# A change to a kernel

A Trainium2 kernel in raw Bass for eight cores. Each change is traced through the code before it is run; then its result is given, and at the end why.

## The inputs

From the reference program:

~~~python
kernel_name = 'mk_recurrent_d1_jaxref_2048_3717c6'
~~~

The reference program's inputs, by name, type and shape, before any split over the cores:

~~~text
L0_attn_x: float32 [4, 4096, 2048]
L0_attn_nu_log: float32 [256]
L0_attn_theta_log: float32 [256]
L0_attn_B_re: float32 [256, 2048]
L0_attn_B_im: float32 [256, 2048]
L0_attn_C_re: float32 [2048, 256]
L0_attn_C_im: float32 [2048, 256]
L0_attn_D: float32 [2048]
L0_ffn_w_router: float32 [2048]
L0_ffn_b_router: float32 []
L0_ffn_norm1_w: float32 [2048]
L0_ffn_wv: float32 [2048, 2048]
L0_ffn_bv: float32 [2048]
L0_ffn_wo: float32 [2048, 2048]
L0_ffn_norm2_w: float32 [2048]
L0_ffn_w_gate: float32 [2048, 5632]
L0_ffn_w_up: float32 [2048, 5632]
L0_ffn_w_down: float32 [5632, 2048]
~~~

## The kernel

This version passes the check below. Parts that the changes do not touch are left out, as marked.

~~~python
import numpy as np
import contextlib
import concourse.bass as bass
import concourse.mybir as mybir
from concourse.bass_utils import run_bass_kernel_spmd
F32 = mybir.dt.float32
BF16 = mybir.dt.bfloat16
U8 = mybir.dt.uint8
AL = mybir.AluOpType
AF = mybir.ActivationFunctionType
D = 2048
NK = 16
T = 2048
TS = 1024
NSUB = 2
FFC = 44
NG = 2
NR = 5
NWT = 32 + 2 * FFC + 3 * NK
L = 512
NCH = T // L
INV_D = float(np.float32(1.0 / D))
TWOPI = float(np.float32(2 * np.pi))
PI = float(np.pi)
C_NU, C_TH, C_MAG, C_COS, C_SIN = 0, 2, 4, 6, 8
C_S1, C_S2 = 10, 12
C_SW = 14
C_GR, C_GIM = 16, 18
C_BS = 20
C_T1, C_GAM = 24, 26
C_WR, C_WI = 28, 30
STARTS = [3, 6, 9, 12, 14, 16, 19, 21]
def stream_tile(w):
    if w < 64:
        return w % 32
    return 32 + (w - 64) % (NWT - 32)
def w_p3(s, e):
    return 32 * s + e
def w_p4(s, d):
    return 32 * s + NK + d
def w_p5(s, j):
    return 64 + (NWT - 32) * s + 2 * j
def w_p6(s, d):
    return 64 + (NWT - 32) * s + 2 * FFC + 3 * d
def unit_bank(u):
    return u % 4 if u < 32 else (u - 32) % 6
def gu_pair(s, n):
    return n % 3 if s == 0 else (n + 2) % 4
def dn_bank(d):
    return 4 if d % 2 == 0 else 0
def xh_no(s, d):
    if s == 0:
        return d if d < 8 else None
    return None if 4 <= d < 10 else 8 + d if d < 4 else 2 + d
def hsq_no(s, d):
    return 32 + NK * s + d
R_START = 24
def u_units(c):
    return 3 * c if c < NCH else 3 * NCH + 2 * (c - NCH)
def build_nc():
    nc = bass.Bass("TRN2", target_bir_lowering=False)
    xT = nc.dram_tensor("xT", [D, T], F32, kind="ExternalInput")
    xNB = nc.dram_tensor("xNB", [D, T], F32, kind="ExternalInput")
    wst = nc.dram_tensor("wst", [NWT, 128, 2048], F32, kind="ExternalInput")
    Bcat = nc.dram_tensor("Bcat", [128, NK * 512], F32, kind="ExternalInput")
    vparams = nc.dram_tensor("vparams", [128, 64], F32, kind="ExternalInput")
    router_w = nc.dram_tensor("router_w", [128, 16], F32, kind="ExternalInput")
    lru_in = nc.dram_tensor("lru_in", [128, 4], F32, kind="ExternalInput")
    brouter = nc.dram_tensor("brouter", [128, 1], F32, kind="ExternalInput")
    cmask = nc.dram_tensor("cmask", [128, 1], F32, kind="ExternalInput")
    out_d = nc.dram_tensor("out", [D, T], F32, kind="ExternalOutput")
    hsp = nc.dram_tensor("hspill", [D, T], F32)
    rowsp = nc.dram_tensor("rowspill", [2 * NSUB, TS], F32)
    m_bc = nc.alloc_sbuf_tensor("m_bc", [128, T], F32)
    r_bc = nc.alloc_sbuf_tensor("r_bc", [128, T], F32)
    rr1_bc = nc.alloc_sbuf_tensor("rr1_bc", [128, T], F32)
    mask_bc = nc.alloc_sbuf_tensor("mask_bc", [128, T], U8)
    Hbf = nc.alloc_sbuf_tensor("Hbf", [128, 4 * T], BF16)
    vp = nc.alloc_sbuf_tensor("vp", [128, 64], F32)
    small = nc.alloc_sbuf_tensor("small", [128, 32], F32)
    ones_f = nc.alloc_sbuf_tensor("ones_f", [128, 128], F32)
    ones_bf = nc.alloc_sbuf_tensor("ones_bf", [128, 128], BF16)
    negones_bf = nc.alloc_sbuf_tensor("negones_bf", [128, 1], BF16)
    cmask_sb = nc.alloc_sbuf_tensor("cmask_sb", [128, 1], F32)
    br_sb = nc.alloc_sbuf_tensor("br_sb", [128, 1], F32)
    sw_sb = nc.alloc_sbuf_tensor("sw_sb", [128, 16], F32)
    tm = nc.alloc_sbuf_tensor("tm", [128, 80], F32)
    sw_t = nc.alloc_sbuf_tensor("sw_t", [128, 16], F32)
    arena = nc.alloc_sbuf_tensor("arena", [128, 164 * 256], F32)
    arena_bf = arena.ap().bitcast(BF16)
    def arF(off_kb, cols):
        return arena[:, off_kb * 256:off_kb * 256 + cols]
    def arB(off_kb, cols):
        return arena_bf[:, off_kb * 512:off_kb * 512 + cols]
    ps = [nc.alloc_psum_tensor("ps%d" % i, [128, 512], F32) for i in range(8)]
    x0 = [arF(4 * k, TS) for k in range(NK)]
    v_pl = [Hbf[:, e * TS:(e + 1) * TS] if e < 8 else arB(2 * e, TS) for e in range(NK)]
    h2_pl = [arB(32 + 2 * k, TS) for k in range(NK)]
    h1_pl = [arB(64 + 2 * k, TS) for k in range(NK)]
    ff_pl = [arB(2 * j if j < 16 else 96 + 2 * (j - 16) if j < 28 else 64 + 2 * (j - 28), TS)
             for j in range(FFC)]
    xl = [arF(o, TS) for o in (96, 100, 0, 4, 8, 12)]
    hr0 = [arF(104, TS), arF(108, TS)]
    accS = arF(104, TS)
    rowQ = arF(112, TS)
# ... lines 106 to 108 left out
    t5 = [arF(140, 512), arF(142, 512)]
# ... lines 110 to 126 left out
    es = contextlib.ExitStack()
    def sem(name):
        return es.enter_context(nc.semaphore(name))
    small_in = sem("small_in")
    x0_in = [sem("x0_in%d" % i) for i in range(NK)]
    xl_in = [sem("xl_in%d" % i) for i in range(6)]
    rt_in = [sem("rt_in0"), sem("rt_in1")]
    xh_in = [sem("xh_in%d" % i) for i in range(4)]
# ... lines 135 to 140 left out
    tm_in = sem("tm_in")
    row_out = sem("row_out")
    bc_in = sem("bc_in")
# ... lines 144 to 150 left out
    acc_rdy = sem("acc_rdy")
    st_acc = sem("st_acc")
    sm_mm = sem("sm_mm")
    m_rdy = sem("m_rdy")
    row_cp = sem("row_cp")
    tm_var = sem("tm_var")
    tm_root = sem("tm_root")
    w_sum = sem("w_sum")
    s2_mm = sem("s2_mm")
    rt_acc = sem("rt_acc")
    r_mm = sem("r_mm")
    mask_rdy = sem("mask_rdy")
    xl_sub = sem("xl_sub")
    h1_rdy = sem("h1_rdy")
    p_mm = sem("p_mm")
    p_ev = sem("p_ev")
    v_rdy = sem("v_rdy")
    hsq_rdy = sem("hsq_rdy")
    hsq_mm = sem("hsq_mm")
# ... lines 170 to 191 left out
    def smc(c, w=1):
        return small[:, c:c + w]
    def o_tile(s, d):
        if xh_no(s, d) is None:
            return x0[d] if s == 0 else xl[(2 * NK + d - 4) % 6]
        return xh[xh_no(s, d) % 4]
    def spill_sem(s, d):
        if xh_no(s, d) is None:
            return (spilled_x0, 128) if s == 0 else (spilled_xl[d - 4], 16)
        return spilled[xh_no(s, d) % 4], 16 * (xh_no(s, d) // 4 + 1)
    def tensor(E):
        def weights(w):
            E.wait_ge(w_in[w % NR], 16 * (w // NR + 1))
            return ring[w % NR]
        def square_sum(n, bank, first, last):
            E.wait_ge(hsq_rdy, n + 1)
            for q in range(2):
                mm = E.matmul(ps[bank + q][:, :], ones_bf[:, :], hsq[n % 2][:, q * 512:(q + 1) * 512],
                              start=first, stop=last)
            mm.then_inc(hsq_mm, 1)
        def x_sum(s):
            E.wait_ge(acc_rdy, s + 1)
            for q in range(2):
                E.matmul(ps[6 + q][:, :], ones_f[:, :], accS[:, q * 512:(q + 1) * 512],
                         start=True, stop=True).then_inc(sm_mm, 1)
        def u_pair(c, pr):
            buf = xc[xc_buf[c]]
            E.wait_ge(u_ev, u_units(c) + (1 if c < NCH else 0) + pr)
            for i in range(2):
                for k in range(NK):
                    if i == 0 and k % 4 == 0:
                        E.wait_ge(xc_in[xc_buf[c]][k // 4], 16 * xc_use[c])
                    p = k * 512 + (pr + 2 * i) * 128
                    mm = E.matmul(ps[6 + i][:, :], bcat[:, p:p + 128], buf[:, k * L:(k + 1) * L],
                                  start=k == 0, stop=k == NK - 1)
            mm.then_inc(u_mm, 1)
# ... lines 228 to 240 left out
        def b_sums():
            E.wait_ge(b_in, 16)
            for pl in range(4):
                for k in range(NK):
                    p = k * 512 + pl * 128
                    mm = E.matmul(ps[6][:, pl:pl + 1], bcat[:, p:p + 128], negones_bf[:, :],
                                  start=k == 0, stop=k == NK - 1)
            mm.then_inc(bs_mm, 1)
        E.wait_ge(ones_set, 1)
        for k in range(NK):
            square_sum(k, 4, k == 0, k == NK - 1)
        x_sum(0)
        for s in range(NSUB):
            for e in range(NK):
                wt = weights(w_p3(s, e))
                for q in range(2):
                    u = 64 * s + 2 * e + q
                    if u >= 4:
                        E.wait_ge(p_ev, u - 3 if s == 0 else u - 5)
                    for k in range(NK):
                        if e == 0 and q == 0:
                            E.wait_ge(h1_rdy, NK * s + k + 1)
                        mm = E.matmul(ps[unit_bank(u)][:, :], wt[:, k * 128:(k + 1) * 128],
                                      h1_pl[k][:, q * 512:(q + 1) * 512], start=k == 0, stop=k == NK - 1)
                    mm.then_inc(p_mm, 1)
                if s == 0 and e >= 1:
                    if e == 1:
                        E.wait_ge(row_cp, 1)
                    square_sum(NK + e - 1, 4, e == 1, False)
                if s == 1 and e < 2:
                    square_sum(hsq_no(0, NK - 2 + e), 6, False, e == 1)
            for d in range(NK):
                wt = weights(w_p4(s, d))
                for q in range(2):
                    u = 64 * s + 32 + 2 * d + q
                    if s == 0 and d == 0:
                        E.wait_ge(p_ev, u - 3)
                    elif s == 0 and d == 2:
                        E.wait_ge(row_cp, 2)
                    else:
                        E.wait_ge(p_ev, u - 5)
                    for e in range(NK):
                        if d == 0:
                            E.wait_ge(v_rdy, 32 * s + 2 * e + q + 1)
                        mm = E.matmul(ps[unit_bank(u)][:, :], wt[:, e * 128:(e + 1) * 128],
                                      v_pl[e][:, q * 512:(q + 1) * 512], start=e == 0, stop=e == NK - 1)
                    mm.then_inc(p_mm, 1)
                if s == 0 and d == 0:
                    square_sum(2 * NK - 1, 4, False, True)
                    x_sum(1)
                if d >= 2:
                    if d == 2 and s == 0:
                        E.wait_ge(m_rdy, 2)
                    elif d == 2:
                        E.wait_ge(rms_dve, 1)
# ... lines 296 to 379 left out
    def vector(E):
        def decay_part(step):
            E.wait_ge(act_set, [1, 2, 4, 5][step])
            if step == 0:
                E.tensor_single_scalar(smc(C_S2, 2), smc(C_S2, 2), 0.0, AL.max)
                E.drain()
                E.tensor_tensor(smc(C_MAG, 2), smc(C_S2, 2), smc(C_S1, 2), AL.add).then_inc(dve_set, 1)
            elif step == 1:
                E.tensor_tensor(smc(C_GAM, 2), smc(C_MAG, 2), smc(C_MAG, 2), AL.mult)
                E.drain()
                E.tensor_scalar(smc(C_GAM, 2), smc(C_GAM, 2), -1.0, 1.0, AL.mult, AL.add)
                E.drain()
                E.tensor_single_scalar(smc(C_GAM, 2), smc(C_GAM, 2), 0.0, AL.max).then_inc(dve_set, 1)
            elif step == 2:
                for i in range(8):
                    E.tensor_single_scalar(smc(C_S2, 2), smc(C_S1, 2), PI, AL.is_gt)
                    E.drain()
                    E.scalar_tensor_tensor(smc(C_S1, 2), smc(C_S2, 2), -TWOPI, smc(C_S1, 2), AL.mult, AL.add)
                    E.drain()
                E.sem_inc(dve_set, 1)
            else:
                E.tensor_tensor(smc(C_COS, 2), smc(C_S2, 2), smc(C_S2, 2), AL.mult)
                E.drain()
                E.tensor_scalar(smc(C_COS, 2), smc(C_COS, 2), -2.0, 1.0, AL.mult, AL.add)
                E.drain()
        def mean_of(s):
            for q in range(2):
                cc = s * TS + q * 512
                E.wait_ge(sm_mm, 2 * s + q + 1)
                mm = E.tensor_single_scalar(m_bc[:, cc:cc + 512], ps[6 + q][:, :], INV_D, AL.mult)
            mm.then_inc(m_rdy, 1)
            E.drain()
        M, Q = tm[:, 0:8], tm[:, 8:16]
        var, t0, rv = tm[:, 24:32], tm[:, 32:40], tm[:, 48:56]
        rc, rc2 = tm[:, 56:64], tm[:, 64:72]
        def token_var(s):
            E.wait_ge(tm_in, 32 * (s + 1))
            E.tensor_tensor(t0, M, M, AL.mult)
            E.drain()
            E.scalar_tensor_tensor(var, Q, INV_D, t0, AL.mult, AL.subtract)
            E.drain()
            E.tensor_single_scalar(t0, var, 1e-5, AL.add)
            E.drain()
            E.reciprocal(rc, t0)
            E.drain()
            E.tensor_tensor(rv, var, rc, AL.mult)
            E.drain()
            E.tensor_single_scalar(rv, rv, 1e-6, AL.add)
            E.drain()
            E.reciprocal(t0, rv)
            E.drain()
            E.tensor_tensor(rc2, t0, rc, AL.mult).then_inc(tm_var, 1)
        def router_acc(t):
            k, acc = t % NK, xh[2 + t // NK]
            E.wait_ge(rt_in[t % 2], 16 * (t // 2 + 1))
            if k == 0:
                E.tensor_single_scalar(acc, xh[t % 2], sw_sb[:, 0:1], AL.mult).then_inc(rt_acc, 1)
            else:
                E.scalar_tensor_tensor(acc, xh[t % 2], sw_sb[:, k:k + 1], acc, AL.mult, AL.add).then_inc(rt_acc, 1)
            E.drain()
        def router_mask(s):
# ... lines 441 to 449 left out
            for q in range(2):
                cs = slice(s * TS + q * 512, s * TS + (q + 1) * 512)
                mm = E.tensor_single_scalar(mask_bc[:, cs], pT[q], br_sb[:, 0:1], AL.is_lt)
            mm.then_inc(mask_rdy, 1)
        def h1_sub(s, k):
            if s == 0:
                E.tensor_tensor(x0[k], x0[k], m_bc[:, 0:TS], AL.subtract).then_inc(xl_sub, 1)
            else:
                n = NK + k
                E.wait_ge(xl_in[n % 6], 16 * (n // 6 + 1))
                E.tensor_tensor(xl[n % 6], xl[n % 6], m_bc[:, TS:2 * TS], AL.subtract).then_inc(xl_sub, 1)
        def rms_of(s):
            E.wait_ge(hsq_mm, hsq_no(s, NK))
            for q in range(2):
                E.tensor_scalar(rms2[s][:, q * 512:(q + 1) * 512], ps[6 + q][:, :], INV_D, 1e-6, AL.mult, AL.add)
            E.drain()
            E.reciprocal(rms2[s][:, 0:512], rms2[s][:, 0:512])
            E.reciprocal(rms2[s][:, 512:1024], rms2[s][:, 512:1024])
            E.drain().then_inc(rms_dve, 1)
        def h2_scale(s, i):
            if s == 1:
                E.wait_ge(hr_in[2], 16 * (i + 1))
                E.tensor_tensor(hr1, hr1, rms2[1], AL.mult).then_inc(h2_tt, 1)
                return
            buf = hr0[i % 2]
            src = x0[NK - 1 - i] if i < 8 else buf
            if i >= 8:
                E.wait_ge(hr_in[i % 2], 16 * ((i - 8) // 2 + 1))
            elif i >= 2:
                E.wait_ge(h2_rdy, i - 1)
            E.tensor_tensor(buf, src, rms2[0], AL.mult).then_inc(h2_tt, 1)
# ... lines 481 to 514 left out
        def chunk_turn():
            a, b, c, d = tab[:, re_end], tab[:, im_end], tab[:, re_one], tab[:, im_one]
            E.tensor_tensor(smc(C_WR, 2), a, c, AL.mult)
            E.tensor_tensor(smc(C_S1, 2), b, d, AL.mult)
            E.tensor_tensor(smc(C_WI, 2), a, d, AL.mult)
            E.tensor_tensor(smc(C_S2, 2), b, c, AL.mult)
            E.drain()
            E.tensor_tensor(smc(C_WR, 2), smc(C_WR, 2), smc(C_S1, 2), AL.subtract)
            E.tensor_tensor(smc(C_WI, 2), smc(C_WI, 2), smc(C_S2, 2), AL.add)
            E.drain()
            E.tensor_single_scalar(smc(C_WI, 2), smc(C_WI, 2), -1.0, AL.mult)
            E.drain()
        def nb_var_of(c):
            E.wait_ge(u_mm, u_units(c) + 1)
            E.tensor_single_scalar(nbm, ps[6][:, :], INV_D, AL.mult)
            E.drain()
            E.tensor_tensor(pT[0], nbm, nbm, AL.mult)
            E.drain()
            E.scalar_tensor_tensor(nbr, ps[7][:, :], INV_D, pT[0], AL.mult, AL.subtract).then_inc(u_ev, 1)
            E.drain()
            E.tensor_single_scalar(nbr, nbr, 1e-5, AL.add)
            E.drain()
            E.reciprocal(nbr, nbr)
            E.drain().then_inc(nb_var, 1)
# ... lines 539 to 551 left out
        def turn(g):
            ur, ui, cr, ci = upl[2 * g], upl[2 * g + 1], cpl[2 * g], cpl[2 * g + 1]
            E.tensor_tensor(pT[0], ur, Rre[g], AL.mult)
            E.tensor_tensor(cr, ui, Rim[g], AL.mult)
            E.tensor_tensor(pT[1], ur, Rim[g], AL.mult)
            E.tensor_tensor(ci, ui, Rre[g], AL.mult)
            E.drain()
            E.tensor_tensor(cr, pT[0], cr, AL.subtract)
            E.tensor_tensor(ci, pT[1], ci, AL.add)
            E.drain()
# ... lines 562 to 595 left out
        E.memset(ones_bf[:, :], 1.0)
        E.memset(negones_bf[:, :], -1.0)
        E.drain().then_inc(ones_set, 1)
        for k in range(NK):
            E.wait_ge(x0_in[k], 16)
            if k == 0:
                continue
            E.tensor_tensor(accS, x0[0] if k == 1 else accS, x0[k], AL.add)
            E.drain()
            if k % 2 == 1 and k < 9:
                decay_part(k // 2)
        E.sem_inc(acc_rdy, 1)
        mean_of(0)
        for k in range(NK):
            h1_sub(0, k)
            if k == 8:
                token_var(0)
        E.wait_ge(bc_in, 32)
        for s in range(NSUB):
            c0 = s * TS
            for e in range(NK):
                if s == 1 and e == 0:
                    E.wait_ge(bc_in, 64)
                for q in range(2):
                    n = 32 * s + 2 * e + q
                    u = 64 * s + 2 * e + q
                    cc = c0 + q * 512
                    E.wait_ge(p_mm, u + 1)
                    if n >= 2:
                        E.wait_ge(v_rdy, n - 1)
                    E.tensor_tensor(t5[q], ps[unit_bank(u)][:, :], rr1_bc[:, cc:cc + 512],
                                    AL.mult).then_inc(p_ev, 1)
                if s == 0:
                    E.wait_ge(xl_in[e % 6], 16 * (e // 6 + 1))
                    if e == 0:
                        E.tensor_copy(accS, xl[0]).then_inc(st_acc, 1)
                    else:
                        E.tensor_tensor(accS, accS, xl[e % 6], AL.add).then_inc(st_acc, 1)
                    E.drain()
                if s == 1 and e == 2:
                    rms_of(0)
                    E.wait_ge(rms_rdy, 1)
# ... lines 638 to 644 left out
            for d in range(NK):
                u = 64 * s + 32 + 2 * d
                if s == 0 and d == 1:
                    mean_of(1)
                xt = o_tile(s, d)
                n = xh_no(s, d)
                if s == 1 or n is not None:
                    if n is None:
                        m = 2 * NK + d - 4
                        E.wait_ge(xl_in[m % 6], 16 * (m // 6 + 1))
                    else:
                        E.wait_ge(xh_in[n % 4], 16 * (n // 4 + 1))
                    E.tensor_tensor(xt, xt, m_bc[:, c0:c0 + TS], AL.subtract)
                    E.drain()
                E.tensor_tensor(xt, xt, r_bc[:, c0:c0 + TS], AL.mult)
                E.drain()
                for q in range(2):
                    E.wait_ge(p_mm, u + q + 1)
                    E.tensor_tensor(xt[:, q * 512:(q + 1) * 512], xt[:, q * 512:(q + 1) * 512],
                                    ps[unit_bank(u + q)][:, :], AL.add).then_inc(p_ev, 1)
                if s == 0 and d >= 1:
                    h1_sub(1, d - 1)
                    if d == NK - 1:
                        h1_sub(1, d)
                    if d == 6:
                        token_var(1)
                if s == 1 and d < 4:
                    h2_scale(0, 12 + d)
                if s == 1 and d == 4:
# ... lines 674 to 759 left out
    def scalar(E):
        def decay_part(step):
            if step == 0:
                E.activation(smc(C_S1, 2), smc(C_NU, 2), AF.Abs)
                E.drain()
                E.activation(smc(C_S1, 2), smc(C_S1, 2), AF.Exp, bias=0.0, scale=-1.0)
                E.drain()
                E.activation(smc(C_S1, 2), smc(C_S1, 2), AF.Ln, bias=1.0, scale=1.0)
                E.copy(smc(C_S2, 2), smc(C_NU, 2))
                E.drain().then_inc(act_set, 1)
            elif step == 1:
                E.wait_ge(dve_set, 1)
                E.activation(smc(C_MAG, 2), smc(C_MAG, 2), AF.Exp, bias=0.0, scale=1.0)
                E.drain()
                E.activation(smc(C_MAG, 2), smc(C_MAG, 2), AF.Exp, bias=0.0, scale=-1.0).then_inc(act_set, 1)
                E.activation(smc(C_TH, 2), smc(C_TH, 2), AF.Exp, bias=0.0, scale=1.0)
                E.drain()
            elif step == 2:
                E.wait_ge(dve_set, 2)
                E.activation(smc(C_GAM, 2), smc(C_GAM, 2), AF.Sqrt, bias=0.0, scale=1.0).then_inc(act_set, 1)
                E.copy(smc(C_S1, 2), smc(C_TH, 2)).then_inc(act_set, 1)
            else:
                E.wait_ge(dve_set, 3)
                E.activation(smc(C_SIN, 2), smc(C_S1, 2), AF.Sin, bias=0.0, scale=1.0)
                E.activation(smc(C_S2, 2), smc(C_S1, 2), AF.Sin, bias=0.0, scale=0.5)
                E.drain().then_inc(act_set, 1)
        def square(n, src):
            if n >= 2:
                E.wait_ge(hsq_mm, n - 1)
            E.activation(hsq[n % 2], src, AF.Square, bias=0.0, scale=1.0).then_inc(hsq_rdy, 1)
        def rows_out(row, bank):
            E.copy(row[0:1, 0:512], ps[bank][0:1, :])
            E.copy(row[0:1, 512:1024], ps[bank + 1][0:1, :]).then_inc(row_cp, 1)
        def token_root(s):
            E.wait_ge(tm_var, s + 1)
            E.activation(tm[:, 56:72], tm[:, 56:72], AF.Sqrt, bias=0.0, scale=1.0).then_inc(tm_root, 1)
        def h1_scale(s, k):
            E.wait_ge(xl_sub, NK * s + k + 1)
            if s == 1:
                E.wait_ge(p_mm, 32)
            E.activation(h1_pl[k], x0[k] if s == 0 else xl[(NK + k) % 6], AF.Identity, bias=0.0,
                         scale=vp[:, 16 + k:16 + k + 1]).then_inc(h1_rdy, 1)
        def hr_load(s, i):
            if s == 0:
                k = NK - 1 - i
                E.wait_ge(*spill_sem(0, k))
                E.wait_ge(h2_rdy, i - 1)
                E.dma_start(out=hr0[i % 2], in_=hsp[k * 128:(k + 1) * 128, 0:TS]).then_inc(hr_in[i % 2], 16)
            else:
                E.wait_ge(*spill_sem(1, i))
                E.wait_ge(h2_rdy, NK + i)
                E.dma_start(out=hr1, in_=hsp[i * 128:(i + 1) * 128, TS:2 * TS]).then_inc(hr_in[2], 16)
        def h2_cast(s, i):
            n = NK * s + i
            k = NK - 1 - i if s == 0 else i
            if s == 0 and i == 0:
                E.wait_ge(spilled_x0, 128)
            E.wait_ge(h2_tt, n + 1)
            E.activation(h2_pl[k], hr0[i % 2] if s == 0 else hr1, AF.Identity, bias=0.0,
                         scale=vp[:, 32 + k:32 + k + 1]).then_inc(h2_rdy, 1)
        def nb_square(c, k):
            n = NK * c + k
            buf = xc[xc_buf[c]]
            if k % 4 == 0:
                E.wait_ge(xc_in[xc_buf[c]][k // 4], 16 * xc_use[c])
            if k >= 8:
                E.wait_ge(nsq_mm, (NK - 1) * c + k - 7)
            elif c >= 1:
                E.wait_ge(u_mm, u_units(c - 1) + 1)
            E.activation(sqr[k % 8], buf[:, k * L:(k + 1) * L], AF.Square, bias=0.0, scale=1.0).then_inc(nsq_rdy, 1)
        E.wait_ge(small_in, 80)
        for k in range(NK):
            if k % 2 == 0 and k < 8:
                decay_part(k // 2)
            E.wait_ge(x0_in[k], 16)
            square(k, x0[k])
        E.wait_ge(hsq_mm, NK)
        rows_out(rowQ, 4)
        for k in range(NK):
            h1_scale(0, k)
            if k == 10:
                token_root(0)
        for s in range(NSUB):
            for e in range(NK):
                for q in range(2):
                    u = 64 * s + 2 * e + q
                    E.wait_ge(p_ev, u + 1)
                    E.activation(v_pl[e][:, q * 512:(q + 1) * 512], t5[q], AF.Identity,
                                 bias=vp[:, 48 + e:48 + e + 1], scale=1.0).then_inc(v_rdy, 1)
                if s == 0:
                    E.wait_ge(xl_in[e % 6], 16 * (e // 6 + 1))
                    square(NK + e, xl[e % 6])
                if s == 1 and e == 2:
                    E.wait_ge(rms_dve, 1)
                    E.activation(rms2[0], rms2[0], AF.Sqrt, bias=0.0, scale=1.0).then_inc(rms_rdy, 1)
# ... lines 855 to 858 left out
            for d in range(NK):
# ... lines 860 to 864 left out
                if s == 0 and d >= 1:
                    h1_scale(1, d - 1)
                    if d == NK - 1:
                        h1_scale(1, d)
                    if d == 7:
                        token_root(1)
                if s == 1 and d < 4:
                    h2_cast(0, 12 + d)
                    if d < 2:
# ... lines 874 to 910 left out
    def sync(E):
        def rows_of(t, k, s):
            return t[k * 128:(k + 1) * 128, s * TS:(s + 1) * TS]
        def xl_load(n):
            if n >= NK + 6:
                E.wait_ge(h1_rdy, n - 5)
            elif n >= 6:
                E.wait_ge(st_acc, n - 5)
                E.wait_ge(hsq_rdy, NK + n - 5)
            elif n >= 2:
                E.wait_ge(h1_rdy, NK)
            E.dma_start(out=xl[n % 6], in_=rows_of(xT, n % NK if n < 2 * NK else n - 2 * NK + 4, 1)
                        ).then_inc(xl_in[n % 6], 16)
        def xh_load(s, d):
            n = xh_no(s, d)
            if n >= 4:
                prev = [(t, k) for t in range(2) for k in range(NK) if xh_no(t, k) == n - 4][0]
                E.wait_ge(spilled[n % 4], 16 * (n // 4))
                E.wait_ge(hsq_rdy, hsq_no(*prev) + 1)
            E.dma_start(out=xh[n % 4], in_=rows_of(xT, d, s)).then_inc(xh_in[n % 4], 16)
        def to_tokens(s):
            E.wait_ge(m_rdy, s + 1)
            E.wait_ge(row_cp, s + 1)
            E.dma_start(out=tm[:, 0:8], in_=m_bc[0:1, s * TS:(s + 1) * TS]).then_inc(tm_in, 16)
            E.dma_start(out=tm[:, 8:16], in_=rowQ[0:1, :]).then_inc(tm_in, 16)
        def to_rows(s):
            E.wait_ge(tm_root, s + 1)
            for i in range(2):
                E.dma_start(out=rowsp[2 * s + i].rearrange("(p j) -> p j", j=8),
                            in_=tm[:, 56 + 8 * i:64 + 8 * i]).then_inc(row_out, 16)
            E.wait_ge(row_out, 32 * (s + 1))
            cs = slice(s * TS, (s + 1) * TS)
            E.dma_start(out=rr1_bc[:, cs], in_=rowsp[2 * s + 1:2 * s + 2, :].broadcast_to([128, TS])
                        ).then_inc(bc_in, 16)
            E.dma_start(out=r_bc[:, cs], in_=rowsp[2 * s:2 * s + 1, :].broadcast_to([128, TS])
                        ).then_inc(bc_in, 16)
        E.dma_start(out=vp[:, :], in_=vparams.ap()).then_inc(small_in, 16)
        E.dma_start(out=small[:, 0:4], in_=lru_in.ap()).then_inc(small_in, 16)
        E.dma_start(out=sw_sb[:, :], in_=router_w.ap()).then_inc(small_in, 16)
        E.dma_start(out=br_sb[:, :], in_=brouter.ap()).then_inc(small_in, 16)
        E.dma_start(out=cmask_sb[:, :], in_=cmask.ap()).then_inc(small_in, 16)
        for k in range(NK):
            E.dma_start(out=x0[k], in_=rows_of(xT, k, 0)).then_inc(x0_in[k], 16)
        for n in range(2):
            xl_load(n)
        for d in range(3):
            xh_load(0, d)
        to_tokens(0)
        to_rows(0)
        for n in range(2, NK + 6):
            xl_load(n)
        for s in range(NSUB):
            for d in range(NK):
# ... lines 964 to 971 left out
                if s == 1 or d < 8:
                    E.wait_ge(p_ev, 64 * s + 32 + 2 * d + 2)
                    E.dma_start(out=rows_of(hsp, d, s), in_=o_tile(s, d)).then_inc(spill_sem(s, d)[0], 16)
                if s == 0 and d == 4:
                    to_tokens(1)
                if s == 0 and d == 9:
                    to_rows(1)
                if s == 0 and 1 <= d < NK - 5:
                    xl_load(NK + d + 5)
            if s == 0:
# ... lines 982 to 986 left out
        def x6_load(s, d):
            if NK * s + d >= 2:
                E.wait_ge(ep_done, 2 * (NK * s + d - 2) + 2)
            E.dma_start(out=xh[d % 2], in_=rows_of(xT, d, s)).then_inc(x6_in[d % 2], 16)
        def h6_load(s, d):
            n = NK * s + d
            if n >= 2:
                E.wait_ge(stored[d % 2], 16 * (n // 2))
            E.dma_start(out=xh[2 + d % 2], in_=rows_of(hsp, d, s)).then_inc(h6_in[d % 2], 16)
# ... lines 996 to 1017 left out
    def gpsimd(E):
        def b_load():
            E.wait_ge(p_mm, 96)
            E.dma_start(out=bcat, in_=Bcat.ap()).then_inc(b_in, 16)
        def chunk_load(c):
# ... lines 1023 to 1038 left out
            for i in range(4):
                E.dma_start(out=buf[:, 4 * i:4 * i + 4, :],
                            in_=src[:, 4 * i:4 * i + 4, cc:cc + L]).then_inc(xc_in[xc_buf[c]][i], 16)
        for w in range(64 + 2 * (NWT - 32)):
            if w >= NR:
                used = w - NR
                i = (used - 64) % (NWT - 32)
                s = (used - 64) // (NWT - 32)
# ... lines 1047 to 1071 left out
_CACHE = {}
# ... lines 1073 to 1096 left out
    def col16(v):
        return np.ascontiguousarray(np.asarray(v, f32).reshape(NK, 128).T)
    vparams = np.zeros((128, 64), f32)
# ... lines 1100 to 1117 left out
        m.update(xT=xs, xNB=xnb, cmask=cm)
        in_maps.append(m)
    return in_maps
def kernel(**inputs):
    in_maps = _pack_inputs(inputs)
    if "nc" not in _CACHE:
        _CACHE["nc"] = build_nc()
    nc = _CACHE["nc"]
    res = run_bass_kernel_spmd(nc, in_maps, core_ids=list(range(8)))
    out = np.empty((4, 4096, D), np.float32)
    for c in range(8):
        b, half = c // 2, c % 2
        out[b, half * T:(half + 1) * T, :] = res.results[c]["out"].T
    return out
~~~

## The check

Each version is built for the chip and then run in the instruction-level simulator with its race detector on. The run must end, and the outputs must be finite and agree with the reference within bounds. A version can fail by a data race, a semaphore race, a deadlock, NaN or inf, wrong values, a read of memory that it has not written, or a refusal by the build. The simulator fills memory that was never written with NaN and refuses most reads of bytes that still belong to an earlier tile.

## Change 1, to the kernel above

~~~diff
--- before.py
+++ after.py
@@ -43,7 +43,21 @@
 def w_p6(s, d):
     return 64 + (NWT - 32) * s + 2 * FFC + 3 * d
 def unit_bank(u):
-    return u % 4 if u < 32 else (u - 32) % 6
+    if u < 7:
+        return [0, 1, 2, 3, 6, 4, 5][u]
+    return [0, 1, 2, 3, 6][(u - 7) % 5] if u < 32 else (u - 32) % 6
+def unit_ahead(u):
+    return max(w for w in range(u) if unit_bank(w) == unit_bank(u))
+DVE_CAST = [2, 5, 8, 11, 14]
+NCA = NK - len(DVE_CAST)
+def act_casts(k):
+    return k + 1 - dve_casts(k)
+def dve_casts(k):
+    return len([t for t in DVE_CAST if t <= k])
+def st_tiles(e):
+    if e < 3:
+        return []
+    return [e - 3] if e < 13 else [2 * e - 16, 2 * e - 15]
 def gu_pair(s, n):
     return n % 3 if s == 0 else (n + 2) % 4
 def dn_bank(d):
@@ -70,7 +84,7 @@
     cmask = nc.dram_tensor("cmask", [128, 1], F32, kind="ExternalInput")
     out_d = nc.dram_tensor("out", [D, T], F32, kind="ExternalOutput")
     hsp = nc.dram_tensor("hspill", [D, T], F32)
-    rowsp = nc.dram_tensor("rowspill", [2 * NSUB, TS], F32)
+    rowsp = nc.dram_tensor("rowspill", [2, TS], F32)
     m_bc = nc.alloc_sbuf_tensor("m_bc", [128, T], F32)
     r_bc = nc.alloc_sbuf_tensor("r_bc", [128, T], F32)
     rr1_bc = nc.alloc_sbuf_tensor("rr1_bc", [128, T], F32)
@@ -86,6 +100,8 @@
     sw_sb = nc.alloc_sbuf_tensor("sw_sb", [128, 16], F32)
     tm = nc.alloc_sbuf_tensor("tm", [128, 80], F32)
     sw_t = nc.alloc_sbuf_tensor("sw_t", [128, 16], F32)
+    w1n = tm.ap().bitcast(BF16)[:, 112:112 + 2 * NK]
+    cpair, negc = tm[:, 24:26], tm[:, 0:NK]
     arena = nc.alloc_sbuf_tensor("arena", [128, 164 * 256], F32)
     arena_bf = arena.ap().bitcast(BF16)
     def arF(off_kb, cols):
@@ -127,6 +143,7 @@
     es = contextlib.ExitStack()
     def sem(name):
         return es.enter_context(nc.semaphore(name))
+    vp_in = sem("vp_in")
     small_in = sem("small_in")
     x0_in = [sem("x0_in%d" % i) for i in range(NK)]
     xl_in = [sem("xl_in%d" % i) for i in range(6)]
@@ -155,6 +172,14 @@
     row_cp = sem("row_cp")
     tm_var = sem("tm_var")
     tm_root = sem("tm_root")
+    w1_set = sem("w1_set")
+    c_mm = sem("c_mm")
+    c_rd = sem("c_rd")
+    var_rdy = sem("var_rdy")
+    rr_dve = sem("rr_dve")
+    rr_rdy = sem("rr_rdy")
+    r_dve = sem("r_dve")
+    r_rdy = sem("r_rdy")
     w_sum = sem("w_sum")
     s2_mm = sem("s2_mm")
     rt_acc = sem("rt_acc")
@@ -162,6 +187,7 @@
     mask_rdy = sem("mask_rdy")
     xl_sub = sem("xl_sub")
     h1_rdy = sem("h1_rdy")
+    h1_dve = sem("h1_dve")
     p_mm = sem("p_mm")
     p_ev = sem("p_ev")
     v_rdy = sem("v_rdy")
@@ -246,39 +272,64 @@
                     mm = E.matmul(ps[6][:, pl:pl + 1], bcat[:, p:p + 128], negones_bf[:, :],
                                   start=k == 0, stop=k == NK - 1)
             mm.then_inc(bs_mm, 1)
+        def c_sum(e, wt):
+            for k in range(NK):
+                mm = E.matmul(ps[7][:, 2 * e:2 * e + 2], wt[:, k * 128:(k + 1) * 128], w1n[:, 2 * k:2 * k + 2],
+                              start=k == 0, stop=k == NK - 1)
+            mm.then_inc(c_mm, 1)
         E.wait_ge(ones_set, 1)
+        E.wait_ge(w1_set, 1)
+        first = [weights(w_p3(0, e)) for e in range(2)]
+        for e in range(2):
+            c_sum(e, first[e])
         for k in range(NK):
+            if k in DVE_CAST:
+                E.wait_ge(h1_dve, dve_casts(k))
+            else:
+                E.wait_ge(h1_rdy, act_casts(k))
+            for u in range(4):
+                mm = E.matmul(ps[unit_bank(u)][:, :], first[u // 2][:, k * 128:(k + 1) * 128],
+                              h1_pl[k][:, u % 2 * 512:(u % 2 + 1) * 512], start=k == 0, stop=k == NK - 1)
+                if k == NK - 1:
+                    mm.then_inc(p_mm, 1)
             square_sum(k, 4, k == 0, k == NK - 1)
+        E.wait_ge(c_rd, 2)
         x_sum(0)
         for s in range(NSUB):
-            for e in range(NK):
+            for e in range(2 if s == 0 else 0, NK):
                 wt = weights(w_p3(s, e))
+                if s == 0:
+                    if e == 2:
+                        E.wait_ge(m_rdy, 1)
+                    E.wait_ge(c_rd, e)
+                    c_sum(e, wt)
                 for q in range(2):
                     u = 64 * s + 2 * e + q
-                    if u >= 4:
-                        E.wait_ge(p_ev, u - 3 if s == 0 else u - 5)
+                    if u in (5, 6):
+                        E.wait_ge(var_rdy, u - 4)
+                    elif u >= 7:
+                        E.wait_ge(p_ev, unit_ahead(u) + 1)
                     for k in range(NK):
-                        if e == 0 and q == 0:
-                            E.wait_ge(h1_rdy, NK * s + k + 1)
+                        if s == 1 and e == 0 and q == 0:
+                            E.wait_ge(h1_rdy, NCA + k + 1)
                         mm = E.matmul(ps[unit_bank(u)][:, :], wt[:, k * 128:(k + 1) * 128],
                                       h1_pl[k][:, q * 512:(q + 1) * 512], start=k == 0, stop=k == NK - 1)
                     mm.then_inc(p_mm, 1)
-                if s == 0 and e >= 1:
-                    if e == 1:
-                        E.wait_ge(row_cp, 1)
-                    square_sum(NK + e - 1, 4, e == 1, False)
+                if s == 0 and e >= 4:
+                    for t in st_tiles(e - 1):
+                        if t == 0:
+                            E.wait_ge(p_ev, 7)
+                        square_sum(NK + t, 4, t == 0, False)
                 if s == 1 and e < 2:
                     square_sum(hsq_no(0, NK - 2 + e), 6, False, e == 1)
             for d in range(NK):
                 wt = weights(w_p4(s, d))
                 for q in range(2):
                     u = 64 * s + 32 + 2 * d + q
-                    if s == 0 and d == 0:
-                        E.wait_ge(p_ev, u - 3)
-                    elif s == 0 and d == 2:
-                        E.wait_ge(row_cp, 2)
+                    if s == 0 and d == 2:
+                        E.wait_ge(row_cp, 1)
                     else:
-                        E.wait_ge(p_ev, u - 5)
+                        E.wait_ge(p_ev, unit_ahead(u) + 1)
                     for e in range(NK):
                         if d == 0:
                             E.wait_ge(v_rdy, 32 * s + 2 * e + q + 1)
@@ -286,7 +337,9 @@
                                       v_pl[e][:, q * 512:(q + 1) * 512], start=e == 0, stop=e == NK - 1)
                     mm.then_inc(p_mm, 1)
                 if s == 0 and d == 0:
+                    square_sum(2 * NK - 2, 4, False, False)
                     square_sum(2 * NK - 1, 4, False, True)
+                    E.wait_ge(p_ev, 32)
                     x_sum(1)
                 if d >= 2:
                     if d == 2 and s == 0:
@@ -409,11 +462,38 @@
                 mm = E.tensor_single_scalar(m_bc[:, cc:cc + 512], ps[6 + q][:, :], INV_D, AL.mult)
             mm.then_inc(m_rdy, 1)
             E.drain()
+        def norms_of_first():
+            for q in range(2):
+                cs = slice(q * 512, (q + 1) * 512)
+                E.tensor_tensor(rowQ[:, cs], m_bc[:, cs], m_bc[:, cs], AL.mult)
+                E.drain()
+                if q == 0:
+                    E.wait_ge(hsq_mm, NK)
+                E.scalar_tensor_tensor(r_bc[:, cs], ps[4 + q][:, :], INV_D, rowQ[:, cs],
+                                       AL.mult, AL.subtract).then_inc(var_rdy, 1)
+                E.drain()
+                E.tensor_scalar(rr1_bc[:, cs], r_bc[:, cs], 1.0 + 1e-6, 1e-11, AL.mult, AL.add)
+                E.drain()
+                E.reciprocal(rr1_bc[:, cs], rr1_bc[:, cs]).then_inc(rr_dve, 1)
+        def scale_of_first():
+            for q in range(2):
+                cs = slice(q * 512, (q + 1) * 512)
+                E.tensor_single_scalar(r_bc[:, cs], r_bc[:, cs], 1e-5, AL.add)
+            E.drain()
+            for q in range(2):
+                cs = slice(q * 512, (q + 1) * 512)
+                E.reciprocal(r_bc[:, cs], r_bc[:, cs]).then_inc(r_dve, 1)
+        def c_read(e):
+            E.wait_ge(c_mm, max(e + 1, 2))
+            E.tensor_copy(cpair, ps[7][:, 2 * e:2 * e + 2]).then_inc(c_rd, 1)
+            E.drain()
+            E.tensor_tensor(negc[:, e:e + 1], cpair[:, 0:1], cpair[:, 1:2], AL.add)
+            E.drain()
         M, Q = tm[:, 0:8], tm[:, 8:16]
         var, t0, rv = tm[:, 24:32], tm[:, 32:40], tm[:, 48:56]
         rc, rc2 = tm[:, 56:64], tm[:, 64:72]
-        def token_var(s):
-            E.wait_ge(tm_in, 32 * (s + 1))
+        def token_var():
+            E.wait_ge(tm_in, 32)
             E.tensor_tensor(t0, M, M, AL.mult)
             E.drain()
             E.scalar_tensor_tensor(var, Q, INV_D, t0, AL.mult, AL.subtract)
@@ -451,13 +531,10 @@
                 cs = slice(s * TS + q * 512, s * TS + (q + 1) * 512)
                 mm = E.tensor_single_scalar(mask_bc[:, cs], pT[q], br_sb[:, 0:1], AL.is_lt)
             mm.then_inc(mask_rdy, 1)
-        def h1_sub(s, k):
-            if s == 0:
-                E.tensor_tensor(x0[k], x0[k], m_bc[:, 0:TS], AL.subtract).then_inc(xl_sub, 1)
-            else:
-                n = NK + k
-                E.wait_ge(xl_in[n % 6], 16 * (n // 6 + 1))
-                E.tensor_tensor(xl[n % 6], xl[n % 6], m_bc[:, TS:2 * TS], AL.subtract).then_inc(xl_sub, 1)
+        def h1_sub(k):
+            n = NK + k
+            E.wait_ge(xl_in[n % 6], 16 * (n // 6 + 1))
+            E.tensor_tensor(xl[n % 6], xl[n % 6], m_bc[:, TS:2 * TS], AL.subtract).then_inc(xl_sub, 1)
         def rms_of(s):
             E.wait_ge(hsq_mm, hsq_no(s, NK))
             for q in range(2):
@@ -596,26 +673,30 @@
         E.memset(ones_bf[:, :], 1.0)
         E.memset(negones_bf[:, :], -1.0)
         E.drain().then_inc(ones_set, 1)
+        E.wait_ge(vp_in, 16)
+        E.tensor_single_scalar(w1n[:, 0:2 * NK:2], vp[:, 16:32], -1.0, AL.mult)
+        E.drain()
+        E.scalar_tensor_tensor(w1n[:, 1:2 * NK:2], vp[:, 16:32], -1.0, w1n[:, 0:2 * NK:2], AL.mult, AL.subtract)
+        E.drain().then_inc(w1_set, 1)
         for k in range(NK):
             E.wait_ge(x0_in[k], 16)
-            if k == 0:
-                continue
-            E.tensor_tensor(accS, x0[0] if k == 1 else accS, x0[k], AL.add)
-            E.drain()
-            if k % 2 == 1 and k < 9:
-                decay_part(k // 2)
+            if k in DVE_CAST:
+                E.tensor_single_scalar(h1_pl[k], x0[k], vp[:, 16 + k:17 + k], AL.mult).then_inc(h1_dve, 1)
+            if k >= 1:
+                E.tensor_tensor(accS, x0[0] if k == 1 else accS, x0[k], AL.add)
+                E.drain()
         E.sem_inc(acc_rdy, 1)
+        for e in range(2):
+            c_read(e)
         mean_of(0)
-        for k in range(NK):
-            h1_sub(0, k)
-            if k == 8:
-                token_var(0)
-        E.wait_ge(bc_in, 32)
+        norms_of_first()
         for s in range(NSUB):
             c0 = s * TS
             for e in range(NK):
                 if s == 1 and e == 0:
-                    E.wait_ge(bc_in, 64)
+                    E.wait_ge(bc_in, 32)
+                if s == 0 and e >= 2:
+                    c_read(e)
                 for q in range(2):
                     n = 32 * s + 2 * e + q
                     u = 64 * s + 2 * e + q
@@ -623,15 +704,28 @@
                     E.wait_ge(p_mm, u + 1)
                     if n >= 2:
                         E.wait_ge(v_rdy, n - 1)
-                    E.tensor_tensor(t5[q], ps[unit_bank(u)][:, :], rr1_bc[:, cc:cc + 512],
-                                    AL.mult).then_inc(p_ev, 1)
+                    if s == 0:
+                        E.scalar_tensor_tensor(t5[q], m_bc[:, cc:cc + 512], negc[:, e:e + 1],
+                                               ps[unit_bank(u)][:, :], AL.mult, AL.add)
+                        E.drain()
+                        if e == 0:
+                            E.wait_ge(rr_rdy, q + 1)
+                        E.tensor_tensor(t5[q], t5[q], rr1_bc[:, cc:cc + 512], AL.mult).then_inc(p_ev, 1)
+                    else:
+                        E.tensor_tensor(t5[q], ps[unit_bank(u)][:, :], rr1_bc[:, cc:cc + 512],
+                                        AL.mult).then_inc(p_ev, 1)
                 if s == 0:
-                    E.wait_ge(xl_in[e % 6], 16 * (e // 6 + 1))
-                    if e == 0:
-                        E.tensor_copy(accS, xl[0]).then_inc(st_acc, 1)
-                    else:
-                        E.tensor_tensor(accS, accS, xl[e % 6], AL.add).then_inc(st_acc, 1)
-                    E.drain()
+                    for t in st_tiles(e):
+                        E.wait_ge(xl_in[t % 6], 16 * (t // 6 + 1))
+                        if t == 0:
+                            E.tensor_copy(accS, xl[0]).then_inc(st_acc, 1)
+                        else:
+                            E.tensor_tensor(accS, accS, xl[t % 6], AL.add).then_inc(st_acc, 1)
+                        E.drain()
+                    if e == 4:
+                        scale_of_first()
+                    if e in (6, 8, 10, 12):
+                        decay_part(e // 2 - 3)
                 if s == 1 and e == 2:
                     rms_of(0)
                     E.wait_ge(rms_rdy, 1)
@@ -648,14 +742,15 @@
                     mean_of(1)
                 xt = o_tile(s, d)
                 n = xh_no(s, d)
-                if s == 1 or n is not None:
-                    if n is None:
-                        m = 2 * NK + d - 4
-                        E.wait_ge(xl_in[m % 6], 16 * (m // 6 + 1))
-                    else:
-                        E.wait_ge(xh_in[n % 4], 16 * (n // 4 + 1))
-                    E.tensor_tensor(xt, xt, m_bc[:, c0:c0 + TS], AL.subtract)
-                    E.drain()
+                if s == 0 and d == 0:
+                    E.wait_ge(r_rdy, 2)
+                if n is not None:
+                    E.wait_ge(xh_in[n % 4], 16 * (n // 4 + 1))
+                elif s == 1:
+                    m = 2 * NK + d - 4
+                    E.wait_ge(xl_in[m % 6], 16 * (m // 6 + 1))
+                E.tensor_tensor(xt, xt, m_bc[:, c0:c0 + TS], AL.subtract)
+                E.drain()
                 E.tensor_tensor(xt, xt, r_bc[:, c0:c0 + TS], AL.mult)
                 E.drain()
                 for q in range(2):
@@ -663,11 +758,11 @@
                     E.tensor_tensor(xt[:, q * 512:(q + 1) * 512], xt[:, q * 512:(q + 1) * 512],
                                     ps[unit_bank(u + q)][:, :], AL.add).then_inc(p_ev, 1)
                 if s == 0 and d >= 1:
-                    h1_sub(1, d - 1)
+                    h1_sub(d - 1)
                     if d == NK - 1:
-                        h1_sub(1, d)
+                        h1_sub(d)
                     if d == 6:
-                        token_var(1)
+                        token_var()
                 if s == 1 and d < 4:
                     h2_scale(0, 12 + d)
                 if s == 1 and d == 4:
@@ -790,12 +885,12 @@
         def rows_out(row, bank):
             E.copy(row[0:1, 0:512], ps[bank][0:1, :])
             E.copy(row[0:1, 512:1024], ps[bank + 1][0:1, :]).then_inc(row_cp, 1)
-        def token_root(s):
-            E.wait_ge(tm_var, s + 1)
+        def token_root():
+            E.wait_ge(tm_var, 1)
             E.activation(tm[:, 56:72], tm[:, 56:72], AF.Sqrt, bias=0.0, scale=1.0).then_inc(tm_root, 1)
         def h1_scale(s, k):
-            E.wait_ge(xl_sub, NK * s + k + 1)
             if s == 1:
+                E.wait_ge(xl_sub, k + 1)
                 E.wait_ge(p_mm, 32)
             E.activation(h1_pl[k], x0[k] if s == 0 else xl[(NK + k) % 6], AF.Identity, bias=0.0,
                          scale=vp[:, 16 + k:16 + k + 1]).then_inc(h1_rdy, 1)
@@ -827,18 +922,16 @@
             elif c >= 1:
                 E.wait_ge(u_mm, u_units(c - 1) + 1)
             E.activation(sqr[k % 8], buf[:, k * L:(k + 1) * L], AF.Square, bias=0.0, scale=1.0).then_inc(nsq_rdy, 1)
-        E.wait_ge(small_in, 80)
+        E.wait_ge(vp_in, 16)
         for k in range(NK):
-            if k % 2 == 0 and k < 8:
-                decay_part(k // 2)
             E.wait_ge(x0_in[k], 16)
+            if k not in DVE_CAST:
+                h1_scale(0, k)
             square(k, x0[k])
-        E.wait_ge(hsq_mm, NK)
-        rows_out(rowQ, 4)
-        for k in range(NK):
-            h1_scale(0, k)
-            if k == 10:
-                token_root(0)
+        for q in range(2):
+            cs = slice(q * 512, (q + 1) * 512)
+            E.wait_ge(rr_dve, q + 1)
+            E.activation(rr1_bc[:, cs], rr1_bc[:, cs], AF.Sqrt, bias=0.0, scale=1.0).then_inc(rr_rdy, 1)
         for s in range(NSUB):
             for e in range(NK):
                 for q in range(2):
@@ -847,8 +940,17 @@
                     E.activation(v_pl[e][:, q * 512:(q + 1) * 512], t5[q], AF.Identity,
                                  bias=vp[:, 48 + e:48 + e + 1], scale=1.0).then_inc(v_rdy, 1)
                 if s == 0:
-                    E.wait_ge(xl_in[e % 6], 16 * (e // 6 + 1))
-                    square(NK + e, xl[e % 6])
+                    for t in st_tiles(e):
+                        E.wait_ge(xl_in[t % 6], 16 * (t // 6 + 1))
+                        square(NK + t, xl[t % 6])
+                    if e == 5:
+                        for q in range(2):
+                            cs = slice(q * 512, (q + 1) * 512)
+                            E.wait_ge(r_dve, q + 1)
+                            E.activation(r_bc[:, cs], r_bc[:, cs], AF.Sqrt, bias=0.0, scale=1.0).then_inc(r_rdy, 1)
+                        E.wait_ge(small_in, 64)
+                    if e in (6, 8, 10, 12):
+                        decay_part(e // 2 - 3)
                 if s == 1 and e == 2:
                     E.wait_ge(rms_dve, 1)
                     E.activation(rms2[0], rms2[0], AF.Sqrt, bias=0.0, scale=1.0).then_inc(rms_rdy, 1)
@@ -867,7 +969,7 @@
                     if d == NK - 1:
                         h1_scale(1, d)
                     if d == 7:
-                        token_root(1)
+                        token_root()
                 if s == 1 and d < 4:
                     h2_cast(0, 12 + d)
                     if d < 2:
@@ -913,12 +1015,15 @@
             return t[k * 128:(k + 1) * 128, s * TS:(s + 1) * TS]
         def xl_load(n):
             if n >= NK + 6:
-                E.wait_ge(h1_rdy, n - 5)
+                E.wait_ge(h1_rdy, NCA + n - 5 - NK)
             elif n >= 6:
                 E.wait_ge(st_acc, n - 5)
                 E.wait_ge(hsq_rdy, NK + n - 5)
             elif n >= 2:
-                E.wait_ge(h1_rdy, NK)
+                E.wait_ge(h1_rdy, act_casts(NK - 1))
+                E.wait_ge(h1_dve, dve_casts(NK - 1))
+                E.wait_ge(hsq_rdy, NK)
+                E.wait_ge(acc_rdy, 1)
             E.dma_start(out=xl[n % 6], in_=rows_of(xT, n % NK if n < 2 * NK else n - 2 * NK + 4, 1)
                         ).then_inc(xl_in[n % 6], 16)
         def xh_load(s, d):
@@ -928,35 +1033,30 @@
                 E.wait_ge(spilled[n % 4], 16 * (n // 4))
                 E.wait_ge(hsq_rdy, hsq_no(*prev) + 1)
             E.dma_start(out=xh[n % 4], in_=rows_of(xT, d, s)).then_inc(xh_in[n % 4], 16)
-        def to_tokens(s):
-            E.wait_ge(m_rdy, s + 1)
-            E.wait_ge(row_cp, s + 1)
-            E.dma_start(out=tm[:, 0:8], in_=m_bc[0:1, s * TS:(s + 1) * TS]).then_inc(tm_in, 16)
+        def to_tokens():
+            E.wait_ge(m_rdy, 2)
+            E.wait_ge(row_cp, 1)
+            E.dma_start(out=tm[:, 0:8], in_=m_bc[0:1, TS:2 * TS]).then_inc(tm_in, 16)
             E.dma_start(out=tm[:, 8:16], in_=rowQ[0:1, :]).then_inc(tm_in, 16)
-        def to_rows(s):
-            E.wait_ge(tm_root, s + 1)
+        def to_rows():
+            E.wait_ge(tm_root, 1)
             for i in range(2):
-                E.dma_start(out=rowsp[2 * s + i].rearrange("(p j) -> p j", j=8),
+                E.dma_start(out=rowsp[i].rearrange("(p j) -> p j", j=8),
                             in_=tm[:, 56 + 8 * i:64 + 8 * i]).then_inc(row_out, 16)
-            E.wait_ge(row_out, 32 * (s + 1))
-            cs = slice(s * TS, (s + 1) * TS)
-            E.dma_start(out=rr1_bc[:, cs], in_=rowsp[2 * s + 1:2 * s + 2, :].broadcast_to([128, TS])
-                        ).then_inc(bc_in, 16)
-            E.dma_start(out=r_bc[:, cs], in_=rowsp[2 * s:2 * s + 1, :].broadcast_to([128, TS])
-                        ).then_inc(bc_in, 16)
-        E.dma_start(out=vp[:, :], in_=vparams.ap()).then_inc(small_in, 16)
+            E.wait_ge(row_out, 32)
+            E.dma_start(out=rr1_bc[:, TS:2 * TS], in_=rowsp[1:2, :].broadcast_to([128, TS])).then_inc(bc_in, 16)
+            E.dma_start(out=r_bc[:, TS:2 * TS], in_=rowsp[0:1, :].broadcast_to([128, TS])).then_inc(bc_in, 16)
+        E.dma_start(out=vp[:, :], in_=vparams.ap()).then_inc(vp_in, 16)
+        for k in range(NK):
+            E.dma_start(out=x0[k], in_=rows_of(xT, k, 0)).then_inc(x0_in[k], 16)
+        for n in range(2):
+            xl_load(n)
         E.dma_start(out=small[:, 0:4], in_=lru_in.ap()).then_inc(small_in, 16)
         E.dma_start(out=sw_sb[:, :], in_=router_w.ap()).then_inc(small_in, 16)
         E.dma_start(out=br_sb[:, :], in_=brouter.ap()).then_inc(small_in, 16)
         E.dma_start(out=cmask_sb[:, :], in_=cmask.ap()).then_inc(small_in, 16)
-        for k in range(NK):
-            E.dma_start(out=x0[k], in_=rows_of(xT, k, 0)).then_inc(x0_in[k], 16)
-        for n in range(2):
-            xl_load(n)
         for d in range(3):
             xh_load(0, d)
-        to_tokens(0)
-        to_rows(0)
         for n in range(2, NK + 6):
             xl_load(n)
         for s in range(NSUB):
@@ -973,9 +1073,9 @@
                     E.wait_ge(p_ev, 64 * s + 32 + 2 * d + 2)
                     E.dma_start(out=rows_of(hsp, d, s), in_=o_tile(s, d)).then_inc(spill_sem(s, d)[0], 16)
                 if s == 0 and d == 4:
-                    to_tokens(1)
+                    to_tokens()
                 if s == 0 and d == 9:
-                    to_rows(1)
+                    to_rows()
                 if s == 0 and 1 <= d < NK - 5:
                     xl_load(NK + d + 5)
             if s == 0:
@@ -1040,6 +1140,8 @@
                 E.dma_start(out=buf[:, 4 * i:4 * i + 4, :],
                             in_=src[:, 4 * i:4 * i + 4, cc:cc + L]).then_inc(xc_in[xc_buf[c]][i], 16)
         for w in range(64 + 2 * (NWT - 32)):
+            if 2 <= w < NR:
+                E.wait_ge(x0_in[4 * w - 1], 16)
             if w >= NR:
                 used = w - NR
                 i = (used - 64) % (NWT - 32)
~~~

### Trace

1. Hunks in order.
- `unit_bank`: units 0–6 get banks 0,1,2,3,6,4,5; units 7–31 cycle 0,1,2,3,6. New `unit_ahead`, `DVE_CAST`, cast counts, `st_tiles`.
- `rowsp` shrinks to 2 rows. `w1n` (bf16 view of `tm` columns 56–71), `cpair` (24–25) and `negc` (0–15) alias `tm`.
- New semaphores `vp_in`, `w1_set`, `c_mm`, `c_rd`, `var_rdy`, `rr_*`, `r_*`, `h1_dve`.
- TensorE: `c_sum` into `ps[7]`, units 0–3 interleaved with the first squares, new bank waits, second-half squares moved.
- VectorE: `norms_of_first`, `scale_of_first`, `c_read`; casts of five tiles; half 0 no longer subtracts the mean from `x0` up front; `decay_part` moves to e = 6, 8, 10, 12.
- ScalarE: raw casts, square roots in place, moved squares and decay.
- Sync: changed waits and load order; token round trip only for half 1. GpSimd: weights 2–4 wait on `x0_in`.

2. `w1n`: who writes it first? VectorE waits `vp_in` 16, writes the even columns with -w in bf16, drains, writes the odd columns with (-w) - bf16(-w), drains with `w1_set`. TensorE waits `w1_set` 1 before `c_sum`. Each `w1n[:, 2 * k:2 * k + 2]` is 4 bytes at a 4-byte offset. The two output columns add up to -Σ W·w, so `m * negc + ps` equals W applied to w(x - m). The old centred product is reproduced apart from rounding.

3. The `tm` aliases: can a later writer reach them too soon? `to_tokens` writes columns 0–15 after `m_rdy` 2, which is `mean_of(1)` at d=1 on VectorE, behind every half-0 use of `negc`. `token_var` rewrites columns 56–71 at d=6, after VectorE waited `p_mm` past unit 31, hence past `c_sum(15)`. Both are ordered.

4. First TensorE loop. Counts: `act_casts(0)`=1; k=2 waits `h1_dve` 1; k=3 waits `h1_rdy` 3; k=15 waits 11. ScalarE produces 16-5=11 casts and VectorE 5. ScalarE's `square(k)` waits `hsq_mm` k-1, met by the sum of tile k-2, whose casts precede it in both queues. Units 0–3 use banks 0–3 and squares 4 and 5, so open groups never share a bank. The Trainium skill's PSUM page says `first_mm` clears bits across the whole bank; here one group is open per bank. `p_mm` reaches 4 in unit order.

5. `ps[7]`: `c_sum(0)` and `c_sum(1)` run before either is read, since `c_read` waits `max(e + 1, 2)`. The second start clears bits but not columns 0–1. `x_sum(0)` then overwrites the bank; is it held? `E.wait_ge(c_rd, 2)` holds it. At e=2 `m_rdy` 1 means both mean reads ended, so `c_sum(2)` in bank 7 and unit 4 in bank 6 are free. At e=3 `c_rd` 3 comes from `c_read(2)`; at e=15 `c_rd` 15 from `c_read(14)`. A TensorE write never meets a VectorE read in this bank.

6. Unit banks. Unit 5 (bank 4) waits `var_rdy` 1, unit 6 (bank 5) waits 2; each follows the read of that bank's sum. Unit 7, bank 0, waits `p_ev` 1; unit 11, bank 6, has ahead 4 and waits 5; unit 31, bank 6, ahead 26, waits 27. Unit 32, bank 0, ahead 27, waits 28; unit 35, bank 3, ahead 30, waits 31. Units 36 and 37 use banks 4 and 5 after `row_cp` 1. Unit 38 waits 33, and unit 64 has ahead 58 and waits 59, the former u-5.

7. Does the square sum at t=0 enter banks 4/5 while units 5 and 6 are there? `E.wait_ge(p_ev, 7)` requires unit 6 evicted. It stands at e=4, after units 8 and 9; VectorE reaches unit 6 at its e=3 with no need of that sum. No cycle.

8. Second-half squares. `st_tiles`: e=3→0, e=12→9, 13→10,11, 14→12,13, 15→14,15, sixteen in all. TensorE sums the tiles of e-1, then 14 and 15 after d=0. Two `hsq` slots: `square` of t=11 at e=13 waits `hsq_mm` 26, met by t=9 in TensorE's e=13; t=13 waits 28, met by t=11 at e=14; t=15 waits 30, met by t=13 at e=15. The d=0 units need `v_rdy` 32, issued before ScalarE's e=15 squares. All advance.

9. `x_sum(1)` writes banks 6 and 7: `p_ev` 32 clears unit 31, and VectorE has done `c_read(15)` before that. It still waits `acc_rdy` 2; its increment lies in lines not printed, in the unchanged block after the e loop.

10. `norms_of_first`: `rowQ` gets m², drained; var = S/D - m² in `r_bc`; `rr1_bc` = 1/(var(1+1e-6)+1e-11). The former rc2 = 1/((var+1e-5)(var/(var+1e-5)+1e-6)) has the same denominator. ScalarE takes the root after `rr_dve`; VectorE waits `rr_rdy` 1 and 2 at e=0. `r_bc` gains 1e-5, is drained and inverted at e=4, rooted by ScalarE at e=5, and awaited with `r_rdy` 2 at d=0. Nothing uses the unfinished values.

11. Eviction: `scalar_tensor_tensor` has one PSUM input, an SBUF input and a [128,1] fp32 scalar, legal. A drain precedes the in-place multiply that increments `p_ev`. `t5[q]` is protected by `v_rdy` n-1.

12. Arena. `xl_load(2)` to `(5)` overwrite `x0[0..3]`. Readers are ScalarE casts and squares, VectorE casts and the sum; the load waits `h1_rdy` 11, `h1_dve` 5, `hsq_rdy` 16 and `acc_rdy` 1. `v_pl[8..15]` lie on `x0[4..7]`; their writes follow `p_ev` from VectorE, behind all its reads. `x0[8..15]` stay raw until the output loop, which now always subtracts `m_bc`, so the mean is removed once.

13. Half 1: TensorE waits `h1_rdy` 12 to 27; ScalarE counts 11+k+1. `xl_load(22)` waits 11+22-5-16=12, the cast of tile 16, which shares slot 4. `xl_sub` now starts at zero and is awaited at k+1. `h1_pl` is overwritten only after `p_mm` 32. These agree.

14. Decay: ScalarE waits `small_in` 64, the full sum of four DMAs. Step 0 gives `act_set` 1, VectorE `dve_set` 1 at e=6; ScalarE needs it at e=8; step 2 raises `act_set` to 4, step 3 to 5. VectorE's waits 1, 2, 4, 5 are met within the same e. VectorE at e=6 waits ScalarE's square t=3, needing `hsq_mm` 18 from TensorE's e=5. No circular wait.

15. Sync: removing `to_tokens(0)` and `to_rows(0)` lowers `tm_in`, `row_out` and `bc_in` to 32 and `row_cp`, `tm_root` to 1; the printed waits match. GpSimd waits `x0_in[7]`, `[11]`, `[15]`, loads that depend on nothing. The ring-release waits for later weights are left out; printed `p_mm` counts and order are unchanged, and each `c_sum` precedes its tile's counted units.

16. Rounding: h1 is now cast before centring, so error scales with |x| rather than |x-m|. Could that exceed the bound? For activations whose token mean is small against their spread the two are about equal; nothing printed in `_pack_inputs` shows an offset.

17. No step leaves a fault. The riskiest access is the shared `ps[7]`, with the c sums between mean sums, closed by `E.wait_ge(c_mm, max(e + 1, 2))` before the reads and by `E.wait_ge(c_rd, 2)`, `E.wait_ge(m_rdy, 1)`, `E.wait_ge(c_rd, e)` and `E.wait_ge(p_ev, 32)` before TensorE's next writes. The forecast is a pass, with residual doubt on the left-out lines.

Verdict before the run: it passes the check (chance of passing: 85 in 100).

### Result

The version passed the check. It also gave the right result on a Trainium2 chip.

## Why change 1 passed

A near version failed with a data race:

~~~text
PsumBankConflict: PSUM bank conflict (core 0): DVE READ(ps7) and the earlier PE WRITE(ps7) both use PSUM bank 7, partitions 0-31, and nothing orders them: the earlier instruction is PE instruction #32 and engine DVE is only synchronized with PE instructions through #16.
Prior Instruction I-81 :  PE Matmult out=[dt.float32@ps7_set+2:[[512, 128], [1, 2]]] in=[dt.bfloat16@tm_set+142:[[160, 128], [1, 2]], dt.bfloat16@arena_set+77696:[[83968, 128], [1, 128]]] start_tensor_calc=False stop_tensor_calc=True tile_size=(128, 128) tile_position=(0, 0)  update:S[c_mm]++1
[cut]
~~~

From that version to this one:

~~~diff
--- before.py
+++ after.py
@@ -485,5 +485,5 @@
                 E.reciprocal(r_bc[:, cs], r_bc[:, cs]).then_inc(r_dve, 1)
         def c_read(e):
-            E.wait_ge(c_mm, e + 1)
+            E.wait_ge(c_mm, max(e + 1, 2))
             E.tensor_copy(cpair, ps[7][:, 2 * e:2 * e + 2]).then_inc(c_rd, 1)
             E.drain()
~~~

The most fragile place is `ps[7]`. `c_sum(0)` and `c_sum(1)` run back to back on TensorE, writing columns 0–1 and 2–3 of one bank, with no wait for a read between them. `c_read(0)` needs only columns 0–1, and a wait for `c_mm` 1 covers the sum that writes them, yet `c_sum(1)` could still be writing the bank, and the PSUM page says that a colliding read can return wrong data.

The near version had `E.wait_ge(c_mm, e + 1)`, and its message shows this. The DVE read of ps7 met a PE write at `ps7_set+2`, which is column 2, so e = 1. PE instruction #32 is the last of that second 16-matmul sum, and DVE was synchronized only through #16, the end of the first.

The Trainium skill's PSUM page gives the rule: two engines must not access the same bank and quadrant at once, whatever the columns. `E.wait_ge(c_mm, max(e + 1, 2))` makes the first read wait for both sums; only e = 0 changes.

Elsewhere `E.wait_ge(c_rd, 2)` holds `x_sum(0)`, and `E.wait_ge(m_rdy, 1)` holds `c_sum(2)` behind the mean reads. For e from 2, `E.wait_ge(c_rd, e)` holds each sum behind the previous read. `E.wait_ge(p_ev, 32)` holds `x_sum(1)` behind `c_read(15)`.

The trace in hindsight. Step 5 decided it: it quoted `max(e + 1, 2)` and saw that both sums finish before either read. The run settles step 16's doubt about casting before centring, for the test's inputs. Step 9 rested on a left-out increment of `acc_rdy`, and step 15 on left-out ring waits; the passing run is consistent with both. The chip result is reported separately and was also right.

To carry over. When several small matmul groups share one PSUM bank, check that each VectorE read waits for every TensorE write that may be in flight to that bank, not only for the columns it reads.
